# A change to a kernel

A Trainium2 kernel in raw Bass. Each change is traced through the code before it is run; then its result is given, and at the end why.

## The inputs

From the reference program:

~~~python
kernel_name = 'mk_flamingo_gated_d1_seqx_r8_c08aa6'
~~~

The reference program's inputs, by name, type and shape:

~~~text
x: float32 [128, 64, 128]
ctx_1024: float32 [128, 64, 128]
g_xattn: float32 [1]
g_ffn: float32 [1]
L0_ffn_router_w: float32 [8, 128]
L0_ffn_experts_bias: float32 [8]
L0_ffn_w1: float32 [8, 128, 256]
L0_ffn_w3: float32 [8, 128, 256]
L0_ffn_w2: float32 [8, 256, 128]
L0_ffn_sw1: float32 [1, 128, 256]
L0_ffn_sw3: float32 [1, 128, 256]
L0_ffn_sw2: float32 [1, 256, 128]
~~~

## The kernel

This version passes the check below. Parts that the changes do not touch are left out, as marked.

~~~python
import concourse.bass as bass
from concourse import mybir
from contextlib import ExitStack
def gated_attention_moe(nc, x, ctx_in, g_xattn, g_ffn, router_w, experts_bias, w1, w3, w2, sw1, sw3, sw2, out):
    fp32 = mybir.dt.float32
    bf16 = mybir.dt.bfloat16
    i32 = mybir.dt.int32
    ALU = mybir.AluOpType
    ACT = mybir.ActivationFunctionType
    X = mybir.AxisListType.X
    P = 128
    B, S, D = x.shape
    NH = 16
    HD = D // NH
    E, _, H = w1.shape
    HC = H // P
    K = 2
    T = 8
    TILE = [4, 8, 8, 8, 8, 8, 8, 8, 4]
    CHUNKS = len(TILE)
    OFF = [sum(TILE[:c]) for c in range(CHUNKS + 1)]
# ... lines 22 to 24 left out
    NEG = -1e30
    DW = D + 2
    SETS = [[0, 1, 2, 3], [4, 5, 6, 7], [8]]
    SET = {c: u for u, cs in enumerate(SETS) for c in cs}
    LAST = [cs[-1] for cs in SETS]
    SPAN = 128
    IDLE = (E - 1) * SPAN + 96
    ROUND = 12582912.0
# ... lines 33 to 35 left out
    DONE = [sure(c) - (sure(c - 1) if c and SET[c - 1] == SET[c] else 0) for c in range(CHUNKS)]
    MOST = max(DONE)
    assert MOST <= P
    QUAD = 2
    PLAIN = range(CHUNKS - 3, CHUNKS)
    SCALED = OFF[PLAIN[0]] // 2
    LATE = {c: 2 * sum(TILE[a] for a in PLAIN if a < c) for c in PLAIN}
    BY_ACT = [range(1, 9), range(7)]
    def tiles_of(w, c, act):
        return sum(TILE[a] for a in range(c) if (a in BY_ACT[w]) == act)
    def chunks_of(w, c, act):
        return sum((a in BY_ACT[w]) == act for a in range(c))
    YR, WR, XG, XN, XT, PR, PV = 6, 8, 16, 3, 1, 3, 6
    WIDTH = [(NH - g) * HD for g in range(NH)]
    ADDED = [[g for g in range(1, 8, 2)] for c in range(CHUNKS)]
    SUMMED = [[g for g in range(NH) if g not in some] for some in ADDED]
    SUMMED_LOW = [max(g for g in some if g < NH // 2) for some in SUMMED]
    def sums_to(c, g):
        return sum(map(len, SUMMED[:c])) + sum(a <= g for a in SUMMED[c])
    def adds_to(c, g):
        return sum(map(len, ADDED[:c])) + sum(a <= g for a in ADDED[c])
    HALF_D = D // 2
    HEADS = [(0, NH // 2, NH // 2), (NH // 2, NH, NH)]
    RPAIRS = [(c, r, min(2, n - r)) for c, n in enumerate(DONE) for r in range(0, n, 2)]
    RPAIR = {(c, r + a): i for i, (c, r, w) in enumerate(RPAIRS) for a in range(w)}
    BLOCK = {(c, r): b for b, (c, r) in enumerate((c, r) for c, n in enumerate(DONE) for r in range(n))}
    BLOCKS = list(BLOCK)
    SPAIRS = [(c, t) for c in range(CHUNKS) for t in range(0, TILE[c], 2)]
    HALF = T // 2
    HALVES = [TILE[c] // HALF for c in range(CHUNKS)]
    HALVED = [OFF[c] // HALF for c in range(CHUNKS + 1)]
# ... lines 67 to 76 stand in the diff
              ('act', 'chain'): 0.2, ('act', 'again'): 6.3, ('act', 'sil'): -1.4, ('act', 'xrT'): 4.1,
              ('act', 'yr'): -1.8, ('pe', 'sums'): 1.3, ('pe', 'chain'): 2.6, ('pe', 'turn'): 2.0,
              ('pe', 'upR'): 4.5, ('pe', 'upS'): 5.2, ('pe', 'down'): 2.9}
# ... lines 80 to 91 stand in the diff
        free["sp"] = 12.
        streams = {}
        def put(engine, name, key, dur, deps):
            streams.setdefault((engine, name), []).append((key, dur, deps))
        def waits(*keys):
            return [(k, HOP) for k in keys if k is not None]
        for c in range(CHUNKS):
            u, last, n = SET[c], c in LAST, TILE[c]
            halves = range(HALVES[c])
# ... lines 101 to 107 left out
            else:
                put("dve", "ln1a", ("ln1a", c), share_of(c, .05, 2.2), landed)
                put("dve", "ln1a", ("mom1", c), share_of(c, .4, 1.2), waits(("inv1", c - 1) if c else None))
# ... lines 111 to 117 left out
            for h in range(2):
                put("dve", "scores", ("max", c, h), share_of(c, .07, .55 + .55 * h), [])
            for h in range(2):
                put("dve", "scores", ("sub", c, h), share_of(c, .07, .58 + .55 * h),
                    waits(("pv", c - 1, NH - 1) if c else None, ("sum", c - 1, 1) if c else None))
            put("act", "exp", ("exp", c), share_of(c, 2.7, 1.6), waits(("sub", c, 1)))
            def after(c, g):
                return ("add", c, g) if g in ADDED[c] else ("SUM", c, g)
            for g in range(NH):
                past = (c, g - PV) if g >= PV else (c - 1, g - PV + NH)
                put("dve", "values", ("pv", c, g), diagonal(c, g),
                    waits(("exp", c), after(*past) if past[0] >= 0 else None))
                for a in (g - 1, g) if g == NH - 1 else (g - 1,):
                    if a in ADDED[c]:
                        put("dve", "values", ("add", c, a), diagonal(c, a), waits(("pv", c, a)))
# ... lines 133 to 139 stand in the diff
            put("dve", "chain", ("att", c), share_of(c, .25, 1.1),
                waits(("SUM", c, SUMMED[c][-1]), ("sum", c, 1)) +
                ([] if c < 2 else waits(("xo", OFF[c - 1] // 2 - 1)) if c - 2 in PLAIN else [(("res", c - 2), 6.)]))
            put("dve", "chain", ("x1", c), share_of(c, .12, 1.17), waits(("load", c)))
            if c in BY_ACT[1]:
                for q in range(n // 2):
                    put("act", "chain", ("nsum2", c, q), 1.0, waits(("x1", c)))
                for q in range(n // 2):
                    put("act", "chain", ("nsq2", c, q), 1.0 + .25 * (q == 0) + .25 * (2 * q + 2 == n), waits(("inv2", c - 1) if c else None))
            else:
                put("dve", "chain", ("ln2a", c), share_of(c, .05, 2.2), [])
                put("dve", "chain", ("mom2", c), share_of(c, .4, 1.2), waits(("inv2", c - 1) if c else None))
            summed = ("nsq2", c, n // 2 - 1) if c in BY_ACT[1] else ("mom2", c)
            put("pool", "inv2", ("inv2", c), 2.4, waits(summed, ("ln2c", c - 2, TILE[c - 2] // 2 - 1) if c > 1 else None))
            free_xn = []
            if c >= XN:
                free_xn = [(("scatter", c - XN, K * TILE[c - XN] // QUAD - 1), 3.)]
            for h in halves:
                put("act", "chain", ("ln2b", c, h), 1.6, waits(("inv2", c)) + free_xn)
            for h in halves:
                put("pe", "chain", ("turn", c, h), .6, waits(("ln2b", c, h), ("att", c)))
                put("act", "chain", ("turned", c, h), .6,
                    waits(("turn", c, h), ("upS", OFF[c - XT + 1] // 2 - 1) if c >= XT else None))
# ... lines 163 to 180 stand in the diff
                    put("dve", "mix", ("mix", c, h), share_of(c, .2, 1.28), [(("back", c), 5.), (("xo", OFF[c + 1] // 2 - 1), HOP)])
            else:
                put("pool", "residual", ("res", c), 1.3, waits(("xo", OFF[c + 1] // 2 - 1), ("ln2c", c, n // 2 - 1)))
                for k in range(K):
                    put("pool", "gather", ("acc", c, k), 1.6, [(("acc", c, 0), 5.)] if k else [(("res", c), 6.)] + [(("post", FINAL[u]), 3.)] + ([(("acc", c - 2, 1), 5.)] if c > 1 else []))
            put("sp", "result", ("result", c), .5,
# ... lines 187 to 193 stand in the diff
            put("pe", "turn", ("tr", i), .2 * w, [(("block", BLOCK[c, r + w - 1]), 3.2)] + waits(("xrT", i - 1) if i else None))
            put("act", "xrT", ("xrT", i), .19 + .08 * w, waits(("tr", i), ("upR", i - 3) if i >= 3 else None))
            put("pe", "upR", ("upR", i), 1.0 * w, [(("block", BLOCK[c, r + w - 1]), 3.8)] + waits(("xrT", i)))
            put("pool", "post", ("post", i), 1.35 * w, waits(("yr", i)))
        for j, (c, t) in enumerate(SPAIRS):
            put("pe", "upS", ("upS", j), 2.0, waits(("turned", c, HALVES[c] - 1)))
        def begin(engine, key, deps):
            if key[0] in ("upR", "upS") and len(seq) >= 2:
                deps = deps + waits(("eo", len(seq) - 2))
# ... lines 203 to 208 left out
        while any(streams.values()):
            best, heads = None, {}
            for (engine, name), tasks in streams.items():
                if tasks:
                    key, dur, deps = tasks[0]
                    at = begin(engine, key, deps)
                    if at is not None:
                        heads.setdefault(engine, []).append((at, name, key, dur))
            for engine, some in heads.items():
                soonest = min(h[0] for h in some)
                pick = min((h for h in some if h[0] <= soonest + AHEAD.get(h[1], .01)),
                           key=lambda h: (URG[engine, h[1]], h[0]))
                if best is None or pick[0] < best[1][0]:
                    best = engine, pick
            engine, (at, name, key, dur) = best
            streams[engine, name].pop(0)
            ends[key] = free[engine] = at + dur
            if key[0] in ("upR", "upS"):
# ... lines 227 to 230 left out
                put("act", "sil", ("sil", n), .06 + .25 * w, waits(key, ("eo", n - 2) if n >= 2 else None))
                put("dve", "eo", ("eo", n), .08 + .29 * w, waits(("sil", n), ("down", n - 2) if n >= 2 else None))
                put("pe", "down", ("down", n), .52 * w, waits(("eo", n), ("evac", n - 1) if n else None))
                if kind == "R":
                    put("act", "yr", ("yr", i), .33 * w, waits(("down", n)) + ([(("post", i - YR), 3.)] if i >= YR else []))
                elif i < SCALED:
                    put("act", "scaled", ("xo", i), .45, waits(("down", n)))
                else:
                    put("dve", "xo", ("xo", i), .48, waits(("down", n)))
# ... lines 240 to 257 left out
    def need(eng, sem, count):
        if count > 0:
            eng.wait_ge(sem, count)
# ... lines 261 to 264 left out
    rows_in = nc.dram_tensor("rows_in", [E * SPAN * P, DW], fp32, kind="Internal").ap()
# ... lines 266 to 274 left out
    with stack:
# ... lines 276 to 285 left out
        bias = sb("bias", [P, E])
        rev = sb("rev", [P, E])
        slot = sb("slot", [P, 1])
# ... lines 289 to 291 left out
        zero = sb("zero", [P, 2])
# ... lines 293 to 297 left out
        xt = sb("xt", [P, 2, T, D])
# ... lines 299 to 320 left out
        lg = sb("lg", [P, T, E])
        lg2 = sb("lg2", [P, T, E])
        eq = sb("eq", [P, T, E])
        key = sb("key", [P, T, E])
        oh = sb("oh", [P, K, T, E])
        mask = sb("mask", [P, T, E], bf16)
        m12 = sb("m12", [P, K, T])
        kk = sb("kk", [P, K, T])
        dd = sb("dd", [P, 2, T])
        posf = sb("posf", [P, T, E])
        posm = sb("posm", [P, K, T, E])
        posr = sb("posr", [P, K, T])
        idx = sb("idx", [P, 2, K, T], i32)
        cur = sb("cur", [P, E])
        front = sb("front", [P, E + 1])
        ahead = sb("ahead", [P, E])
        avail = sb("avail", [P, E])
        prefix = sb("prefix", [P, E + 1])
        origin = sb("origin", [P, E + 1])
        step = sb("step", [P, E])
        passed = sb("passed", [P, E])
        gone = sb("gone", [P, 1])
        upto = sb("upto", [P, E + 1])
        taken = sb("taken", [P, E])
        ones8 = sb("ones8", [P, E])
        table = sb("table", [P, CHUNKS], i32)
        rest = sb("rest", [P, len(SETS), E], i32)
        xr = sb("xr", [P, XG, DW])
        wq = sb("wq", [P, WR, 2 * H])
        xrT = sb("xrT", [P, 3, 2 * P])
        sil = sb("sil", [P, 2, HC, 2 * P])
        eo = sb("eo", [P, 2, HC, 2 * P])
        yr = sb("yr", [P, YR, 2, D])
        xo = sb("xo", [P, OFF[CHUNKS], D])
        ps_o = pb("ps_o", [P, T * D])
        ps_g = [pb(f"ps_g{n}", [P, 2, HC, 2 * P]) for n in range(2)]
        ps_r = pb("ps_r", [P, 512])
        ps_y = pb("ps_y", [P, 512])
        OUT = ps_o[:, :].rearrange("p (h t d) -> p h t d", h=2, t=T)
        TURN = ps_o[:, :].rearrange("p (t d) -> p t d", t=T)
        LOGIT = ps_o[:, 0:T * E].rearrange("p (t e) -> p t e", t=T)
        RANK = ps_o[:, T * E:2 * T * E].rearrange("p (t e) -> p t e", t=T)
# ... lines 363 to 369 stand in the diff
        s_sc = [s["sc0"], s["sc1"]]
        s_xl = [sem(f"s_xl{j}") for j in range(XG)]
        s_wq = [sem(f"s_wq{j}") for j in range(WR)]
        s_ys = [sem(f"s_ys{j}") for j in range(YR)]
        s_acc = [sem(f"s_acc{h}") for h in range(2)]
        s_back = {c: sem(f"s_back{c}") for c in PLAIN}
# ... lines 376 to 386 left out
        def final_posts(c):
            return [(j, max(i for i in range(FINAL[SET[c]] + 1) if i % YR == j)) for j in range(YR)]
# ... lines 389 to 393 left out
        def _(sp):
            def load(c):
# ... lines 396 to 399 left out
                sp.dma_start(xt[:, h, 0:TILE[c]], tokens(x_f, c)).then_inc(s_in[h], 16)
                sp.dma_start(ct[:, h, 0:TILE[c]], tokens(c_f, c)).then_inc(s_ct[h], 16)
            def block_in(b):
# ... lines 403 to 405 left out
                if r == 0:
                    sp.wait_ge(s["tab"], c + 1)
                at = sp.value_load(table[r:r + 1, c:c + 1], min_val=0, max_val=E * SPAN - 1)
                if b >= WR and (b == WR or RPAIR[BLOCKS[b - WR]] > RPAIR[BLOCKS[b - WR - 1]]):
                    sp.wait_ge(s["gu"], PLACE["R", RPAIR[BLOCKS[b - WR]]] + 1)
                sp.dma_start(wq[:, b % WR], wall[bass.ds(at >> 7, 1)].rearrange("e p h -> p (e h)")).then_inc(s_wq[b % WR], 16)
                if r == 0:
                    sp.wait_ge(s_sc[c % 2], SCATTERED[c])
                    if c in LAST:
                        sp.wait_ge(s["zeroed"], 16 * (1 + E * (SET[c] + 1)))
                if b >= XG and (b == XG or RPAIR[BLOCKS[b - XG]] > RPAIR[BLOCKS[b - XG - 1]]):
                    before = RPAIR[BLOCKS[b - XG]]
# ... lines 418 to 424 stand in the diff
            def back(c):
                sp.wait_ge(s["o"], sums_to(CHUNKS - 1, NH))
                for j, last in final_posts(c):
                    sp.wait_ge(s_ys[j], 16 * posted(last))
                for k in range(K):
                    sp.dma_start(late(c, k).rearrange("p t d -> p (t d)"), results_of(c, k)).then_inc(s_back[c], 16)
            def result(c):
                if c in PLAIN:
                    sp.wait_ge(s["mix"], 4 * (c - PLAIN[0] + 1))
                else:
                    sp.wait_ge(s_acc[c % 2], 16 * K * (c // 2 + 1))
                sp.dma_start(tokens(o_f, c), xo[:, OFF[c]:OFF[c + 1]]).then_inc(s["out"], 16)
            load(0)
            sp.dma_start(rw[:], router_w).then_inc(s["small"], 16)
            sp.dma_start(bias[:], experts_bias.partition_broadcast(P)).then_inc(s["small"], 16)
# ... lines 440 to 451 left out
            sp.dma_start(rows_in[IDLE * P:(IDLE + E) * P].rearrange("(n p) d -> p n d", p=P),
                         empty[:].unsqueeze(1).broadcast_to([P, E, DW])).then_inc(s["zeroed"], 16)
# ... lines 454 to 464 left out
            sp.wait_ge(s["out"], 16 * (CHUNKS + 1))
        @block.gpsimd
        def _(pool):
# ... lines 468 to 471 left out
            nc.gpsimd.memset(ones8[:], 1.0).then_inc(s["cst"], 1)
            nc.gpsimd.memset(prefix[:], 0.0).then_inc(s["cst"], 1)
            nc.gpsimd.memset(mhalf[:], -0.5).then_inc(s["cst"], 1)
            nc.gpsimd.memset(zero[:], 0.0).then_inc(s["cst"], 1)
# ... lines 476 to 484 left out
            nc.gpsimd.memset(front[:, E:E + 1], float(IDLE)).then_inc(s["cst"], 1)
            pool.wait_ge(s["ident0"], 3)
            nc.gpsimd.iota(empty_i[:, D + 1:DW], pattern=[[1, 1]], base=TRASH, channel_multiplier=1).then_inc(s["ident"], 1)
# ... lines 488 to 507 left out
            def scatter(c, q):
                n = TILE[c]
                if q == 0:
                    if c >= XN:
                        pool.wait_ge(s_sc[(c - XN) % 2], SCATTERED[c - XN])
                    nc.gpsimd.iota(xn2_i[:, c % XN, :, 0:n, D + 1], pattern=[[n * P, K], [1, n]], base=K * OFF[c] * P,
                                   channel_multiplier=n).then_inc(s["dest"], 1)
                    if c > 1:
                        pool.wait_ge(s_sc[c % 2], SCATTERED[c - 2])
                    pool.wait_ge(s["pos"], c + 1)
                    pool.wait_ge(s["share"], K * (c + 1))
                    pool.wait_ge(s["xnc"], OFF[c + 1])
                    pool.wait_ge(s["dest"], c + 1)
                    if SET[c] and c == SETS[SET[c]][0]:
                        pool.wait_ge(s["zeroed"], 16 * (1 + E * SET[c]))
# ... lines 523 to 529 left out
            def post(i):
                c, r, w = RPAIRS[i]
                pool.wait_ge(s["yev"], i + 1)
# ... lines 533 to 536 left out
            def residual(c):
                pool.wait_ge(s["scaled"], OFF[c + 1] // 2)
                pool.wait_ge(s["x1"], c + 1)
                need(pool, s["res"], 16 * c)
                pool.dma_start(xo[:, OFF[c]:OFF[c + 1]].rearrange("p t d -> p (t d)"),
                               x1[:, c % 2, 0:TILE[c]].rearrange("p t d -> p (t d)"), accum_op=ALU.add).then_inc(s["res"], 16)
            def accumulate(c, k):
                if k == 0:
                    pool.wait_ge(s["res"], 16 * (c + 1))
# ... lines 546 to 562 left out
        def _(dve):
            nc.vector.memset(sc[:], NEG).then_inc(s["route"], 1)
            dve.wait_ge(s["cst"], 11)
            dve.wait_ge(s["ident"], 3)
            dve.wait_ge(s["route"], 1)
            R0 = 1
            def norm_stats(w, c):
                src = xt if w == 0 else x1
# ... lines 571 to 576 left out
                for t in range(TILE[c]):
                    nc.vector.bn_stats(stats[w][:, t, :], src[:, c % 2, t, :]).then_inc(s[f"stats{w}"], 1)
            def moment(w, c):
# ... lines 580 to 585 left out
                nc.vector.tensor_scalar(ve[w][:, 0:n], moments[w][:, 0:n, 1], EPS, None, ALU.add).then_inc(s[f"nmean{w}"], 1)
                nc.vector.tensor_scalar(nmean[w][:, 0:n], moments[w][:, 0:n, 0], -1.0, None, ALU.mult)\
                    .then_inc(s[f"nmean{w}"], 1)
            def over_e(ap):
                return ap.unsqueeze(2).broadcast_to([P, ap.shape[1], E])
            def attend(name, m, g):
                n = TILE[m]
                ch = ct[:, m % 2, 0:n]
                if name in ("max", "sub", "sum"):
                    lo, hi, wide = HEADS[g]
                    part = (slice(None), slice(0, n), slice(lo, hi), slice(0, wide))
                    some = (slice(None), slice(0, n), slice(lo, hi))
                if name == "qk":
                    if g < NH:
# ... lines 600 to 603 left out
                        nc.vector.tensor_tensor(tiled(diag(prod, PR, m, g), n), xn1[:, 0:n, g * HD:], ch[:, :, 0:WIDTH[g]],
                                                ALU.mult).then_inc(s["qk"], 1)
                    if g > 0:
                        dve.wait_ge(s["qk"], NH * m + g)
                        nc.vector.tensor_reduce(sc[:, 0:n, g - 1:NH, g - 1], paired(diag(prod, PR, m, g - 1), n), X,
                                                ALU.add).then_inc(s["score"], 1)
                elif name == "max":
                    dve.wait_ge(s["score"], NH * (m + 1))
                    nc.vector.reduce_max(mx[some], sc[part], X).then_inc(s["mx"], 1)
                elif name == "sub":
                    dve.wait_ge(s["mx"], 2 * m + g + 1)
                    need(dve, s["pv"], NH * m)
                    nc.vector.tensor_tensor(ex[part], sc[part],
                                            mx[some].unsqueeze(3).broadcast_to([P, n, hi - lo, wide]),
                                            ALU.subtract).then_inc(s["sub"], 1)
                elif name == "sum":
                    dve.wait_ge(s["exp"], 2 * m + g + 1)
                    nc.vector.reduce_sum(sm[some], ex[part], X).then_inc(s["sum"], 1)
                    if g == 1:
                        dve.wait_ge(s["sum"], 2 * m + 2)
                        nc.vector.reciprocal(rs[:, 0:n], sm[:, 0:n]).then_inc(s["rs"], 1)
                elif name == "pv":
                    if g == 0:
                        dve.wait_ge(s["exp"], 2 * m + 2)
                    if NH * m + g >= PV:
                        c0, g0 = divmod(NH * m + g - PV, NH)
                        if g0 in ADDED[c0]:
                            dve.wait_ge(s["add"], adds_to(c0, g0))
                        else:
                            dve.wait_ge(s["o"], sums_to(c0, g0))
                    nc.vector.tensor_tensor(paired(diag(pv, PV, m, g), n),
                                            ex[:, 0:n, g:NH, g].unsqueeze(3).broadcast_to([P, n, NH - g, HD]),
                                            by_head(ch)[:, :, 0:NH - g, :], ALU.mult).then_inc(s["pv"], 1)
            def add(m, g):
                n = TILE[m]
# ... lines 639 to 660 stand in the diff
                        nc.vector.tensor_scalar(half_tg[:, 0:1], tg[:, 1:2], -0.5, None, ALU.mult).then_inc(s["halves"], 1)
                        nc.vector.tensor_scalar(half_tg[:, 1:2], tg[:, 1:2], 0.5, None, ALU.mult).then_inc(s["halves"], 1)
                    dve.wait_ge(s["rs"], c + 1)
                    if c > 1 and c - 2 in PLAIN:
                        dve.wait_ge(s["sh"], OFF[c - 1] // 2 - SCALED)
                    elif c > 1:
                        dve.wait_ge(s["res"], 16 * (c - 1))
                    for half in range(2):
                        some = slice(half * NH // 2, (half + 1) * NH // 2)
                        dve.wait_ge(s["o"], sums_to(c, (NH // 2 - 1, NH)[half]))
                        nc.vector.tensor_tensor(by_head(x1[:, h, 0:n])[:, :, some], by_head(OUT[:, half, 0:n]),
                                                rs[:, 0:n, some].unsqueeze(3).broadcast_to([P, n, NH // 2, HD]), ALU.mult)\
                            .then_inc(s["att"], 1)
                elif unit == "x1":
                    dve.wait_ge(s["att"], 2 * (c + 1))
                    nc.vector.scalar_tensor_tensor(x1[:, h, 0:n], x1[:, h, 0:n], tg[:, 0:1], xt[:, h, 0:n], ALU.mult,
# ... lines 677 to 732 stand in the diff
                if n >= 2 and not on_pe(("down", n - 2), up_unit(n)):
                    dve.wait_ge(s["y"], n - 1)
                nc.vector.tensor_tensor(eo[:, n % 2, :, 0:w], sil[:, n % 2, :, 0:w], ps_g[n % 2][:, 1, :, 0:w],
                                        ALU.mult).then_inc(s["eo"], 1)
            def shared(j):
                c, t = SPAIRS[j]
                dve.wait_ge(s["y"], PLACE["S", j] + 1)
                nc.vector.scalar_tensor_tensor(xo[:, OFF[c] + t:OFF[c] + t + 2], tiled(ps_y[:, 0:2 * D], 2), tg[:, 1:2],
                                               x1[:, c % 2, t:t + 2], ALU.mult, ALU.add).then_inc(s["sh"], 1)
            def mix(c, h):
                m, n = 4 * (c - PLAIN[0]) + 2 * h, TILE[c]
                part = slice(h * n // 2, (h + 1) * n // 2)
                dve.wait_ge(s_back[c], 16 * K)
                nc.vector.tensor_tensor(late(c, 0)[:, part], late(c, 0)[:, part], late(c, 1)[:, part], ALU.add)\
                    .then_inc(s["mix"], 1)
                dve.wait_ge(s["sh"], OFF[c + 1] // 2 - SCALED)
                dve.wait_ge(s["mix"], m + 1)
                whole = xo[:, OFF[c] + part.start:OFF[c] + part.stop]
                nc.vector.tensor_tensor(whole, whole, late(c, 0)[:, part], ALU.add)\
                    .then_inc(s["mix"], 1)
            for unit in ORDER["dve"]:
                if unit[0] == "ln1a":
                    norm_stats(0, unit[1])
                elif unit[0] in ("mom1", "mom2"):
                    moment(int(unit[0] == "mom2"), unit[1])
                elif unit[0] in ("qk", "max", "sub", "sum", "pv"):
                    attend(*unit)
                elif unit[0] == "add":
                    add(*unit[1:])
                elif unit[0] == "eo":
# ... lines 763 to 770 stand in the diff
                    finish(*unit)
        @block.scalar
        def _(act):
            act.dma_start(gate[:, 0:1], g_xattn.partition_broadcast(P)).then_inc(s["gates"], 16)
            act.dma_start(gate[:, 1:2], g_ffn.partition_broadcast(P)).then_inc(s["out"], 16)
            act.wait_ge(s["gates"], 16)
            act.wait_ge(s["out"], 16)
            nc.scalar.activation(tg[:], gate[:], ACT.Tanh).then_inc(s["tanh"], 1)
            act.wait_ge(s["rwt"], 1)
            nc.scalar.copy(rwT[:], ps_r[:, 0:E]).then_inc(s["rwtc"], 1)
            def normalise(w, c, ts, copy=0):
                dst = xn1[:] if w == 0 else xn2[:, c % XN, copy, :, 0:D]
                src = xt if w == 0 else x1
                act.wait_ge(s[f"shift{w}"], c + 1)
                for t in ts:
                    nc.scalar.activation(dst[:, t], src[:, c % 2, t], ACT.Identity, bias=shift[w][:, c % 2, t:t + 1],
                                         scale=rstd[w][:, c % 2, t:t + 1]).then_inc(s["xnc" if copy else f"xn{w}"], 1)
            def summed(w, c, q):
                src = xt if w == 0 else x1
# ... lines 790 to 794 left out
                for t in range(2 * q, 2 * q + 2):
                    nc.scalar.activation(junk[w][:, t], src[:, c % 2, t], ACT.Copy, accum_out=sums[w][:, t:t + 1]).then_inc(s[f"sum{w}"], 1)
            def squared(w, c, q):
                src, n = xt if w == 0 else x1, TILE[c]
                if q == 0:
                    act.wait_ge(s[f"sum{w}"], tiles_of(w, c + 1, True))
                    need(act, s[f"shift{w}"], c)
# ... lines 802 to 810 left out
            def finish(unit, c, q=0):
# ... lines 812 to 814 left out
                elif unit == "exp":
                    for g, (lo, hi, wide) in enumerate(HEADS):
                        act.wait_ge(s["sub"], 2 * c + g + 1)
                        part = (slice(None), slice(0, TILE[c]), slice(lo, hi), slice(0, wide))
                        nc.scalar.activation(ex[part], ex[part], ACT.Exp, scale=SCALE).then_inc(s["exp"], 1)
# ... lines 820 to 827 left out
                elif unit == "turned":
                    if c >= XT:
                        act.wait_ge(s["gu"], PLACE["S", OFF[c - XT + 1] // 2 - 1] + 1)
                    act.wait_ge(s["xnt"], OFF[c] + HALF * (q + 1))
                    part = slice(q * HALF, (q + 1) * HALF)
                    nc.scalar.copy(xnT[:, c % XT, part], TURN[:, part]).then_inc(s["xntc"], 1)
                elif unit == "tanh":
                    act.wait_ge(s["d"], c + 1)
                    need(act, s["share"], K * c)
                    nc.scalar.activation(dd[:, 1, 0:TILE[c]], dd[:, 0, 0:TILE[c]], ACT.Tanh, scale=0.5).then_inc(s["th"], 1)
                elif unit == "share":
                    if c == 0:
                        act.wait_ge(s["halves"], 2)
                    act.wait_ge(s["th"], c + 1)
                    for k in range(K):
                        nc.scalar.activation(xn2[:, c % XN, k, 0:TILE[c], D], dd[:, 1, 0:TILE[c]], ACT.Identity,
                                             bias=half_tg[:, 1:2], scale=half_tg[:, k:k + 1]).then_inc(s["share"], 1)
            def gated(n):
                w = P * rows_of(n)
                act.wait_ge(s["gu"], n + 1)
                nc.scalar.activation(sil[:, n % 2, :, 0:w], ps_g[n % 2][:, 0, :, 0:w], ACT.Silu).then_inc(s["sil"], 1)
            def turned(i):
                c, r, w = RPAIRS[i]
                act.wait_ge(s["xt"], i + 1)
                if i >= 3 and not on_pe(("upR", i - 3), ("tr", i)):
                    act.wait_ge(s["gu"], PLACE["R", i - 3] + 1)
                nc.scalar.copy(xrT[:, i % 3, 0:w * P], ps_r[:, 0:w * P]).then_inc(s["turned"], 1)
            def scaled(j):
                c, t = SPAIRS[j]
                act.wait_ge(s["y"], PLACE["S", j] + 1)
                nc.scalar.activation(xo[:, OFF[c] + t:OFF[c] + t + 2], tiled(ps_y[:, 0:2 * D], 2), ACT.Copy, scale=tg[:, 1:2])\
                    .then_inc(s["scaled"], 1)
            def results(i):
                c, r, w = RPAIRS[i]
                act.wait_ge(s["y"], PLACE["R", i] + 1)
                need(act, s_ys[i % YR], 16 * posted(i - YR) if i >= YR else 0)
# ... lines 864 to 866 left out
                last.then_inc(s["yev"], 1)
            for unit in ORDER["act"]:
                if unit[0] == "sil":
                    gated(unit[1])
                elif unit[0] == "xrT":
                    turned(unit[1])
                elif unit[0] == "yr":
                    results(unit[1])
                elif unit[0] == "xo":
                    scaled(unit[1])
# ... lines 877 to 883 left out
        def _(pe):
            pe.wait_ge(s["ident"], 3)
            pe.wait_ge(s["cst"], 11)
            pe.wait_ge(s["small"], 32)
            nc.tensor.transpose(ps_r[:, 0:E], rw[:], ident[0:E, 0:E]).then_inc(s["rwt"], 1)
            pe.wait_ge(s["rwtc"], 1)
# ... lines 890 to 896 stand in the diff
                    pe.wait_ge(s["pv"], NH * m + g + 1)
                products = tiled(diag(pv, PV, m, g), TILE[m])
                split = max(HALF_D - g * HD, 0)
                if split:
                    last = nc.tensor.matmul(OUT[:, 0, 0:TILE[m], g * HD:], ident[:], products[:, :, 0:split],
                                            start=(g == 0), stop=(g == SUMMED_LOW[m]))
                last = nc.tensor.matmul(OUT[:, 1, 0:TILE[m], max(g * HD - HALF_D, 0):], ident[:], products[:, :, split:],
# ... lines 904 to 910 left out
            def logit(c):
                pe.wait_ge(s["xntc"], HALVED[c + 1])
                for t in range(TILE[c]):
                    last = nc.tensor.matmul(LOGIT[:, t], xnT[:, c % XT, t], rwT[:], start=True, stop=True)
                last.then_inc(s["logit"], 1)
            def rank(c):
                n = TILE[c]
                pe.wait_ge(s["mask"], c + 1)
                nc.tensor.matmul(RANK[:, 0:n], below[:], mask[:, 0:n], start=True, stop=False)
                for d in range(1, n):
                    nc.tensor.matmul(RANK[:, d:n], ones[:], mask[:, 0:n - d], start=False, stop=(d == n - 1))
                for t in range(n):
                    last = nc.tensor.matmul(COUNT, ones[:], mask[:, t], start=(t == 0), stop=(t == n - 1))
                last.then_inc(s["rank"], 1)
            def turn_rows(i):
# ... lines 926 to 931 left out
                last.then_inc(s["xt"], 1)
            def up_shared(j):
# ... lines 934 to 939 left out
                if n >= 2 and not on_pe(("down", n - 2), ("upS", j)):
                    pe.wait_ge(s["eo"], n - 1)
# ... lines 942 to 944 left out
                last.then_inc(s["gu"], 1)
            def up_routed(i):
                c, r, w = RPAIRS[i]
                n = PLACE["R", i]
                if i + 1 == len(RPAIRS) or not on_pe(("tr", i + 1), ("upR", i)):
                    pe.wait_ge(s["turned"], i + 1)
                if n >= 2 and not on_pe(("down", n - 2), ("upR", i)):
                    pe.wait_ge(s["eo"], n - 1)
# ... lines 953 to 959 left out
                last.then_inc(s["gu"], 1)
            which = {}
            def look_up(i):
                c, r, w = RPAIRS[i]
                if r == 0:
                    pe.wait_ge(s["tab"], c + 1)
                for a in range(w):
                    which[c, r + a] = pe.value_load(table[r + a:r + a + 1, c:c + 1], min_val=0, max_val=E * SPAN - 1) >> 7
            def down(n):
                kind, i = SEQ[n]
                pe.wait_ge(s["eo"], n + 1)
                if n > 0:
                    past, j = SEQ[n - 1]
                    if past == "S" and j < SCALED:
                        pe.wait_ge(s["scaled"], j + 1)
                    elif past == "S":
                        pe.wait_ge(s["sh"], j + 1 - SCALED)
                    else:
                        pe.wait_ge(s["yev"], j + 1)
# ... lines 979 to 1029 left out
~~~

## The check

Each version is built for the chip and then run in the instruction-level simulator with its race detector on. The run must end, and the outputs must be finite and agree with the reference within bounds. A version can fail by a data race, a semaphore race, a deadlock, NaN or inf, wrong values, a read of memory that it has not written, or a refusal by the build. The simulator fills memory that was never written with NaN and refuses most reads of bytes that still belong to an earlier tile.

## Change 1, to the kernel above

~~~diff
--- before.py
+++ after.py
@@ -67,10 +67,14 @@
     FINAL = {u: RPAIR[LAST[u], DONE[LAST[u]] - 1] for u in range(len(SETS))}
     def posted(i):
         return sum(w for j, (c, r, w) in enumerate(RPAIRS[:i + 1]) if j % YR == i % YR)
+    TOPS, POSS, TABLE = 14, 4, 8
+    PLACED = 11
+    TABS = [PLACED * c for c in range(CHUNKS + 1)]
+    URGENT = (0, 1, CHUNKS - 2, CHUNKS - 1)
     def planned():
         URG = {('sp', 'load'): 2.4, ('sp', 'result'): 3.3, ('sp', 'block'): 7.0, ('sp', 'zero'): 3.9,
               ('sp', 'back'): 0.5, ('dve', 'ln1a'): 5.8, ('dve', 'scores'): 4.1, ('dve', 'values'): -0.4,
-              ('dve', 'sum'): -0.4, ('dve', 'chain'): -0.3, ('dve', 'eo'): -1.0, ('dve', 'xo'): -1.9,
+              ('dve', 'sum'): -0.4, ('dve', 'chain'): -0.3, ('dve', 'slow'): -0.2, ('dve', 'eo'): -1.0, ('dve', 'xo'): -1.9,
               ('dve', 'mix'): -0.6, ('dve', 'tab'): 1.1, ('pool', 'inv1'): 4.9, ('pool', 'inv2'): 1.3,
               ('pool', 'scatter'): 1.1, ('pool', 'post'): 6.1, ('pool', 'gather'): 5.8, ('act', 'nsum'): 5.4,
               ('act', 'scaled'): 0.3, ('pool', 'residual'): 2.5, ('act', 'ln1b'): -1.0, ('act', 'exp'): 4.9,
@@ -80,12 +84,14 @@
         AHEAD = {'tr': 0.8, 'sil': 0.4, 'eo': 0.2, 'upR': 3.0, 'inv2': 0.4, 'scatter': 0, 'down': 0, 'upS': 1.5,
                 'scores': 1.5, 'gather': 0, 'block': 0, 'chain': 0.4, 'turn': 0, 'post': 3.0, 'back': 3.0, 'exp': 0,
                 'ln1b': 0.4, 'sums': 0, 'inv1': 0.2, 'sum': 0.4, 'ln1a': 1.5, 'residual': 0.8, 'result': 0.8,
-                'values': 0.4, 'tab': 0, 'xrT': 3.0}
+                'values': 0.4, 'tab': 0, 'slow': 0, 'xrT': 3.0}
         HOP = .15
         def diagonal(c, g):
             return TILE[c] * WIDTH[g] / 960 + .06
         def summing(c, g):
             return sum(max(.3, w * TILE[c] * .00172 + .05) for w in ((HALF_D, WIDTH[g] - HALF_D) if g < NH // 2 else (WIDTH[g],)) if w)
+        def chain_of(c):
+            return "chain" if c in URGENT else "slow"
         def share_of(c, fixed, whole):
             return fixed + whole * TILE[c] / T
         ends, free, order, seq = {}, {}, {}, []
@@ -133,7 +139,7 @@
                 if g in SUMMED[c]:
                     put("pe", "sums", ("SUM", c, g), summing(c, g),
                         waits(("add", c, g + 1) if g + 1 in ADDED[c] else ("pv", c, g), ("att", c - 1) if c else None,
-                              ("tab", c - 1) if c else None))
+                              ("tab", c - 1, 0) if c else None))
             for h in range(2):
                 put("dve", "sum", ("sum", c, h), share_of(c, .1 + .1 * h, .65 + 1.35 * h),
                     waits(("exp", c), ("att", c - 1) if c else None))
@@ -163,18 +169,22 @@
             put("pe", "chain", ("logit", c), share_of(c, .05, 1.9), waits(("turned", c, HALVES[c] - 1)))
             for q in range(n // 2):
                 put("act", "again", ("ln2c", c, q), .8, waits(("inv2", c)) + free_xn)
-            put("dve", "chain", ("top1", c), share_of(c, 1.1, .4), waits(("logit", c)))
-            put("dve", "chain", ("top2", c), share_of(c, 1.4, .45), [])
-            put("act", "chain", ("tanh", c), .25, waits(("top2", c)))
-            put("act", "chain", ("share", c), .45, free_xn)
-            put("pe", "chain", ("rank", c), share_of(c, .15, .28), waits(("top2", c)))
-            put("dve", "chain", ("pos", c), share_of(c, .8, .5), waits(("rank", c)))
-            put("dve", "tab", ("tab", c), 2.5, waits(("pos", c)))
+            for i in range(TOPS):
+                put("dve", chain_of(c), ("top", c, i), .065 + .067 * n / T, (waits(("logit", c)) if i == 0 else
+                    [(("top", c, i - 1), .12)]) + (waits(("tab", c - 1, 0), ("pos", c - 1, POSS - 1)) if i == 0 and c else []))
+            put("act", "chain", ("tanh", c), .25, waits(("top", c, TOPS - 1)))
+            put("act", "chain", ("share", c), .55, free_xn)
+            put("pe", "chain", ("rank", c), share_of(c, .13, .28), waits(("top", c, TOPS - 2)))
+            for i in range(POSS):
+                put("dve", chain_of(c), ("pos", c, i), .065 + .1 * n / T, [(("pos", c, i - 1), .12)] if i else
+                    waits(("rank", c), ("tab", c - 1, PLACED - 1) if c else None))
+            for i in range(PLACED):
+                put("dve", "tab", ("tab", c, i), .08, [(("tab", c, i - 1), .12)] if i else waits(("pos", c, 0)))
             if last:
-                put("sp", "zero", ("zero", u), 8.8, waits(("tab", c)))
+                put("sp", "zero", ("zero", u), 8.8, waits(("tab", c, PLACED - 1)))
             for q in range(K * n // QUAD):
                 put("pool", "scatter", ("scatter", c, q), (1.0 if q == 0 else 0) + 1.45 * QUAD,
-                    waits(("pos", c), ("share", c), ("ln2c", c, n // 2 - 1)))
+                    waits(("pos", c, POSS - 1), ("share", c), ("ln2c", c, n // 2 - 1)))
             if c in PLAIN:
                 put("sp", "back", ("back", c), 1.0, [(("post", FINAL[u]), 3.)] + waits(("SUM", CHUNKS - 1, SUMMED[-1][-1])))
                 for h in range(2):
@@ -187,7 +197,7 @@
                 waits(("mix", c, 1)) if c in PLAIN else [(("acc", c, 1), 5.)])
         for b, (c, r) in enumerate(BLOCKS):
             put("sp", "block", ("block", b), 1.5,
-                waits(("tab", c), ("zero", SET[c]) if c in LAST else None) + [(("scatter", c, K * TILE[c] // QUAD - 1), 2.)] +
+                waits(("tab", c, TABLE), ("zero", SET[c]) if c in LAST else None) + [(("scatter", c, K * TILE[c] // QUAD - 1), 2.)] +
                 (waits(("upR", RPAIR[BLOCKS[b - WR]])) if b >= WR else []) +
                 ([(("post", RPAIR[BLOCKS[b - XG]]), 2.5)] if b >= XG else []))
         for i, (c, r, w) in enumerate(RPAIRS):
@@ -363,7 +373,7 @@
         COUNT = ps_o[:, 2 * T * E:2 * T * E + E]
         names = ("small w wall cst ident0 ident gates tanh rwt rwtc in0 in1 ct0 ct1 stats0 stats1 moments0 moments1 nmean0 nmean1 rstd0 rstd1 shift0 "
                  "shift1 xn0 xn1 qk scatter_pause score mx sub exp sum rs pv o att x1 add xnt xntc xnc logit "
-                 "route d th share mask rank pos dest tab rest zeroed sc0 sc1 gu sil eo y xt turned yev sh mix out halves sum0 sum1 mean0 mean1 sq0 sq1 ve0 ve1 scaled res").split()
+                 "route d th share mask rank pos dest tab tabs zeroed sc0 sc1 gu sil eo y xt turned yev sh mix out halves sum0 sum1 mean0 mean1 sq0 sq1 ve0 ve1 scaled res").split()
         s = {n: sem("s_" + n) for n in names}
         s_in = [s["in0"], s["in1"]]
         s_ct = [s["ct0"], s["ct1"]]
@@ -418,7 +428,7 @@
                     sp.wait_ge(s_ys[before % YR], 16 * posted(before))
                 sp.dma_start(xr[:, b % XG], rows_in[bass.ds(at * P, P)]).then_inc(s_xl[b % XG], 16)
             def zero(u):
-                sp.wait_ge(s["rest"], u + 1)
+                sp.wait_ge(s["tabs"], TABS[LAST[u]] + 9)
                 for e in range(E):
                     at = sp.value_load(rest[0:1, u, e:e + 1], min_val=0, max_val=(E * SPAN - 1) * P)
                     sp.dma_start(rows_in[bass.ds(at, P)], empty[:]).then_inc(s["zeroed"], 16)
@@ -639,22 +649,11 @@
                 dve.wait_ge(s["pv"], NH * m + g + 1)
                 into = tiled(diag(pv, PV, m, g - 1), n)[:, :, HD:]
                 nc.vector.tensor_tensor(into, into, tiled(diag(pv, PV, m, g), n), ALU.add).then_inc(s["add"], 1)
-            LINKS = 12
-            PLACED = 14
+            CHAIN = 15
             def finish(unit, c):
                 h = c % 2
                 n = TILE[c]
                 tiles = slice(0, n)
-                base = R0 + (LINKS + PLACED) * c
-                def link(ins, n):
-                    ins.then_inc(s["route"], 1)
-                    dve.wait_ge(s["route"], base + n)
-                def top(k, src):
-                    link(nc.vector.reduce_max(m12[:, k, 0:n], src[:, 0:n], X), 2 + 6 * k)
-                    link(nc.vector.tensor_tensor(eq[:, 0:n], src[:, 0:n], over_e(m12[:, k, 0:n]), ALU.is_equal), 3 + 6 * k)
-                    link(nc.vector.tensor_tensor(key[:, 0:n], eq[:, 0:n], rev[:].unsqueeze(1).broadcast_to([P, n, E]), ALU.mult), 4 + 6 * k)
-                    link(nc.vector.reduce_max(kk[:, k, 0:n], key[:, 0:n], X), 5 + 6 * k)
-                    link(nc.vector.tensor_tensor(oh[:, k, tiles], key[:, 0:n], over_e(kk[:, k, 0:n]), ALU.is_equal), 6 + 6 * k)
                 if unit == "att":
                     if c == 0:
                         dve.wait_ge(s["tanh"], 1)
@@ -677,56 +676,96 @@
                                                    ALU.add).then_inc(s["x1"], 1)
                 elif unit == "ln2a":
                     norm_stats(1, c)
-                elif unit == "top1":
+            def top(c, i):
+                n = TILE[c]
+                tiles = slice(0, n)
+                dve.wait_ge(s["route"], R0 + CHAIN * c + min(i, 12))
+                if i == 0:
                     if c == 0:
                         dve.wait_ge(s["small"], 32)
                     dve.wait_ge(s["logit"], c + 1)
-                    link(nc.vector.tensor_tensor(lg[:, 0:n], LOGIT[:, 0:n], bias[:].unsqueeze(1).broadcast_to([P, n, E]), ALU.add), 1)
-                    top(0, lg)
-                elif unit == "top2":
-                    link(nc.vector.scalar_tensor_tensor(lg2[:, 0:n], oh[:, 0, tiles], NEG, lg[:, 0:n], ALU.mult, ALU.add), 7)
-                    top(1, lg2)
-                    nc.vector.tensor_tensor(mask[:, tiles], oh[:, 0, tiles], oh[:, 1, tiles], ALU.add).then_inc(s["mask"], 1)
+                    made = nc.vector.tensor_tensor(lg[:, 0:n], LOGIT[:, 0:n], bias[:].unsqueeze(1).broadcast_to([P, n, E]), ALU.add)
+                elif i == 6:
+                    made = nc.vector.scalar_tensor_tensor(lg2[:, 0:n], oh[:, 0, tiles], NEG, lg[:, 0:n], ALU.mult, ALU.add)
+                elif i == 12:
+                    made = nc.vector.tensor_tensor(mask[:, tiles], oh[:, 0, tiles], oh[:, 1, tiles], ALU.add)
+                    made.then_inc(s["mask"], 1)
+                    return
+                elif i == 13:
                     need(dve, s["th"], c)
                     nc.vector.tensor_tensor(dd[:, 0, 0:n], m12[:, 1, 0:n], m12[:, 0, 0:n], ALU.subtract).then_inc(s["d"], 1)
-            def place(unit, c):
-                n, base = TILE[c], R0 + (LINKS + PLACED) * c + LINKS
-                def link(ins, n):
-                    ins.then_inc(s["route"], 1)
-                    dve.wait_ge(s["route"], base + n)
-                if unit == "pos":
+                    return
+                else:
+                    k, step_ = divmod(i - 1, 6)
+                    src = lg2 if k else lg
+                    if step_ == 0:
+                        made = nc.vector.reduce_max(m12[:, k, 0:n], src[:, 0:n], X)
+                    elif step_ == 1:
+                        made = nc.vector.tensor_tensor(eq[:, 0:n], src[:, 0:n], over_e(m12[:, k, 0:n]), ALU.is_equal)
+                    elif step_ == 2:
+                        made = nc.vector.tensor_tensor(key[:, 0:n], eq[:, 0:n], rev[:].unsqueeze(1).broadcast_to([P, n, E]), ALU.mult)
+                    elif step_ == 3:
+                        made = nc.vector.reduce_max(kk[:, k, 0:n], key[:, 0:n], X)
+                    else:
+                        made = nc.vector.tensor_tensor(oh[:, k, tiles], key[:, 0:n], over_e(kk[:, k, 0:n]), ALU.is_equal)
+                made.then_inc(s["route"], 1)
+            def pos(c, i):
+                n = TILE[c]
+                dve.wait_ge(s["route"], R0 + CHAIN * c + 12 + i)
+                if i == 0:
                     dve.wait_ge(s["rank"], c + 1)
-                    link(nc.vector.tensor_tensor(posf[:, 0:n], RANK[:, 0:n], cur[:].unsqueeze(1).broadcast_to([P, n, E]),
-                                                 ALU.add), 1)
-                    link(nc.vector.tensor_tensor(posm[:, :, 0:n], oh[:, :, 0:n],
-                                                 posf[:, 0:n].unsqueeze(1).broadcast_to([P, K, n, E]), ALU.mult), 2)
-                    link(nc.vector.reduce_sum(posr[:, :, 0:n], posm[:, :, 0:n], X), 3)
+                    need(dve, s["tabs"], TABS[c])
+                    nc.vector.tensor_tensor(posf[:, 0:n], RANK[:, 0:n], cur[:].unsqueeze(1).broadcast_to([P, n, E]),
+                                            ALU.add).then_inc(s["route"], 1)
+                elif i == 1:
+                    nc.vector.tensor_tensor(posm[:, :, 0:n], oh[:, :, 0:n],
+                                            posf[:, 0:n].unsqueeze(1).broadcast_to([P, K, n, E]), ALU.mult).then_inc(s["route"], 1)
+                elif i == 2:
+                    nc.vector.reduce_sum(posr[:, :, 0:n], posm[:, :, 0:n], X).then_inc(s["route"], 1)
+                else:
                     if c > 1:
                         dve.wait_ge(s_sc[c % 2], SCATTERED[c - 2])
                     nc.vector.tensor_scalar(idx[:, c % 2, :, 0:n], posr[:, :, 0:n], float(P), None, ALU.mult).then_inc(s["pos"], 1)
-                    return
-                link(nc.vector.tensor_tensor(cur[:], cur[:], COUNT, ALU.add), 4)
-                part = (0.5 if c in LAST else -0.5) * (P - 1) / P
-                link(nc.vector.scalar_tensor_tensor(ahead[:], cur[:], part, front[:, 0:E], ALU.add, ALU.subtract), 5)
-                link(nc.vector.tensor_scalar(avail[:], ahead[:], ROUND, ROUND, ALU.add, ALU.subtract), 6)
-                link(nc.vector.tensor_tensor_scan(prefix[:, 1:E + 1], ones8[:], avail[:], 0.0, ALU.mult, ALU.add), 7)
-                link(nc.vector.tensor_tensor(origin[:], front[:], prefix[:], ALU.subtract), 8)
-                link(nc.vector.tensor_tensor(step[:], origin[:, 1:E + 1], origin[:, 0:E], ALU.subtract), 9)
-                link(nc.vector.scalar_tensor_tensor(passed[:], prefix[:, 1:E + 1], slot[:, 0:1], step[:], ALU.is_le, ALU.mult), 10)
-                link(nc.vector.reduce_sum(gone[:], passed[:], X), 11)
-                nc.vector.tensor_scalar(table[:, c:c + 1], gone[:], origin[:, 0:1], slot[:, 0:1], ALU.add, ALU.add)\
-                    .then_inc(s["tab"], 1)
-                if c in LAST:
-                    nc.vector.tensor_scalar(rest[:, SET[c]], cur[:], float(P), None, ALU.mult).then_inc(s["rest"], 1)
-                    link(nc.vector.tensor_tensor(front[:, 0:E], front[:, 0:E], avail[:], ALU.add), 12)
-                    dve.wait_ge(s["rest"], SET[c] + 1)
-                    nc.vector.tensor_copy(cur[:], front[:, 0:E]).then_inc(s["route"], 1)
-                    nc.vector.tensor_copy(taken[:], avail[:]).then_inc(s["route"], 1)
-                    dve.wait_ge(s["route"], base + 14)
-                else:
-                    link(nc.vector.tensor_scalar(upto[:], prefix[:], float(DONE[c]), None, ALU.min), 12)
-                    link(nc.vector.tensor_tensor(taken[:], upto[:, 1:E + 1], upto[:, 0:E], ALU.subtract), 13)
-                    link(nc.vector.tensor_tensor(front[:, 0:E], front[:, 0:E], taken[:], ALU.add), 14)
+            def tab(c, i):
+                if i == 0:
+                    dve.wait_ge(s["route"], R0 + CHAIN * c + 13)
+                else:
+                    dve.wait_ge(s["tabs"], TABS[c] + i)
+                if i == 0:
+                    made = nc.vector.tensor_tensor(cur[:], cur[:], COUNT, ALU.add)
+                elif i == 1:
+                    part = (0.5 if c in LAST else -0.5) * (P - 1) / P
+                    made = nc.vector.scalar_tensor_tensor(ahead[:], cur[:], part, front[:, 0:E], ALU.add, ALU.subtract)
+                elif i == 2:
+                    made = nc.vector.tensor_scalar(avail[:], ahead[:], ROUND, ROUND, ALU.add, ALU.subtract)
+                elif i == 3:
+                    made = nc.vector.tensor_tensor_scan(prefix[:, 1:E + 1], ones8[:], avail[:], 0.0, ALU.mult, ALU.add)
+                elif i == 4:
+                    made = nc.vector.tensor_tensor(origin[:], front[:], prefix[:], ALU.subtract)
+                elif i == 5:
+                    made = nc.vector.tensor_tensor(step[:], origin[:, 1:E + 1], origin[:, 0:E], ALU.subtract)
+                elif i == 6:
+                    made = nc.vector.scalar_tensor_tensor(passed[:], prefix[:, 1:E + 1], slot[:, 0:1], step[:], ALU.is_le, ALU.mult)
+                elif i == 7:
+                    made = nc.vector.reduce_sum(gone[:], passed[:], X)
+                elif i == 8:
+                    nc.vector.tensor_scalar(table[:, c:c + 1], gone[:], origin[:, 0:1], slot[:, 0:1], ALU.add, ALU.add)\
+                        .then_inc(s["tab"], 1)
+                    if c in LAST:
+                        made = nc.vector.tensor_scalar(rest[:, SET[c]], cur[:], float(P), None, ALU.mult)
+                    else:
+                        made = nc.vector.tensor_scalar(upto[:], prefix[:], float(DONE[c]), None, ALU.min)
+                elif i == 9:
+                    if c in LAST:
+                        made = nc.vector.tensor_tensor(front[:, 0:E], front[:, 0:E], avail[:], ALU.add)
+                    else:
+                        made = nc.vector.tensor_tensor(taken[:], upto[:, 1:E + 1], upto[:, 0:E], ALU.subtract)
+                else:
+                    if c in LAST:
+                        made = nc.vector.tensor_copy(cur[:], front[:, 0:E])
+                    else:
+                        made = nc.vector.tensor_tensor(front[:, 0:E], front[:, 0:E], taken[:], ALU.add)
+                made.then_inc(s["tabs"], 1)
             def inner(n):
                 w = P * rows_of(n)
                 dve.wait_ge(s["sil"], n + 1)
@@ -763,8 +802,12 @@
                     inner(unit[1])
                 elif unit[0] == "xo":
                     shared(unit[1])
-                elif unit[0] in ("pos", "tab"):
-                    place(*unit)
+                elif unit[0] == "top":
+                    top(*unit[1:])
+                elif unit[0] == "pos":
+                    pos(*unit[1:])
+                elif unit[0] == "tab":
+                    tab(*unit[1:])
                 elif unit[0] == "mix":
                     mix(*unit[1:])
                 else:
@@ -890,7 +933,7 @@
             def attend(m, g):
                 if g == 0 and m > 0:
                     pe.wait_ge(s["att"], 2 * m)
-                    pe.wait_ge(s["tab"], m)
+                    pe.wait_ge(s["tabs"], TABS[m - 1] + 1)
                 if g + 1 in ADDED[m]:
                     pe.wait_ge(s["add"], adds_to(m, g + 1))
                 else:
~~~

### Trace

1. The diff by hunk.
- Constants: `TOPS, POSS, TABLE = 14, 4, 8`, `PLACED = 11`, `TABS[c] = 11*c`, `URGENT = (0, 1, 7, 8)`; new planner stream `slow`.
- Planner: `top1/top2/pos/tab` split into `("top", c, i)`, `("pos", c, i)`, `("tab", c, i)`; dependencies of `SUM`, `zero`, `scatter`, `block` renamed.
- Semaphores: `rest` out, `tabs` in.
- SP `zero(u)` waits `tabs >= TABS[LAST[u]] + 9`.
- DVE: `top`, `pos`, `tab` as single-instruction units, except `tab` at i = 8, which issues two; `CHAIN = 15` on `route`; the copy into `taken` at LAST chunks is dropped.
- DVE dispatch extended.
- PE `attend` waits `tabs >= TABS[m-1] + 1` in place of `tab >= m`.

2. Counts on `route`. The memset gives 1 = R0. Per chunk `top` 0..11 increment (12), `top` 12 and 13 return early, `pos` 0..2 increment (3): 15 = CHAIN. Chunk 0: `top(0,0)` waits 1, `top(0,11)` waits 12 and makes 13, `top(0,12)` and `(0,13)` wait 13, `pos(0,0)` waits 13 and makes 14, `pos(0,3)` waits 16. `top(1,0)` waits 16. Chunk 8: starts at 121, ends at 136. `tab(c,0)` waits `1 + 15c + 13`, the increment of `pos(c,0)`. The step mapping: i = 1..5 gives k = 0, steps 0..4; i = 7..11 gives k = 1, steps 0..4. Counts agree.

3. Counts on `tabs`. Each of i = 0..10 reaches `made.then_inc(s["tabs"], 1)`: 11 a chunk. `tab(c,i)` waits `11c + i`; `pos(c,0)` waits `11c`. `zero(0)` waits 33 + 9 = 42, which is the `rest` write at i = 8 of chunk 3; `zero(2)` waits 97. Both semaphores have the DVE as sole incrementer, in chain order, so each value has one meaning.

4. Does the planner place units so that DVE waits can be met? `top(c,0)` depends on `("pos", c-1, 3)`; `pos(c,0)` on `("tab", c-1, 10)`; `tab(c,0)` on `("pos", c, 0)`; each later i on i − 1. `att(c+1)` in stream `chain` needs `SUM`, which needs `("tab", c, 0)`, reachable through `slow` and `tab`. No cycle appears. The unprinted `sb`, `ORDER` lines are not judged.

5. PSUM `ps_o`. `LOGIT`, `RANK`, `COUNT` lie at its start and alias `OUT` and `TURN`. PE `attend(m, 0)` now waits for `tab(m-1,0)`, the reader of `COUNT`. That unit waited `route` for `pos(m-1,0)`, the reader of `RANK`, and the chain from `top(m-1,0)` covers `LOGIT`. No later `tab` step touches PSUM, so the PE overwrite is closed by `pe.wait_ge(s["tabs"], TABS[m - 1] + 1)`. `rank(c)` waits `mask >= c+1`, after `top(c,12)`, which waited on the `LOGIT` read.

6. `cur`, `front`, `prefix`. `tab(c,0)` writes `cur` after `pos(c,0)` read it (`route` wait). `pos(c+1,0)` reads `cur` after `tabs >= 11(c+1)`. `tab(c+1,0)` waits on `pos(c+1,0)`, which waited the whole previous table chain. At LAST, i = 10 writes `cur` after waiting `tabs` + 10, past the `rest` read at i = 8. `taken` at non-LAST chunks is written at i = 9 before its read at i = 10; the dropped copy has no printed reader.

7. The writes at i = 8 of `tab`. The `table` instruction reads `gone`, `origin`, `slot` and increments only `s["tab"]`. Next writers: `origin` at `tab(c+1,4)`, `gone` at `tab(c+1,7)`. Does any wait carry completion of that read? The DVE never waits on `tab`. Previously PE waited `tab >= m`, and the DVE learned it through `o`; that wait is removed. What remains: the increment of `tabs` comes from the instruction issued directly after on the same engine, and `tab(c,9)` waits on it. The Trainium skill, page "PSUM — Partial Sum Buffer", states that the VectorE queue is strict FIFO; the page "VectorE: DVE Perf Modes" states that the next op does not start until the pipe empties, and warns that this does not make a same-engine read-after-write safe. Here the hazard is write-after-read, with a completion wait on a later same-engine instruction between. The order rests on in-order completion, not on a direct wait.

8. `oh` and `mask`. `top(c,12)` reads `oh`, increments `mask`; PE `rank` waits it, `pos(c,0)` waits `rank`, so `top(c+1,5)` writing `oh` comes after. `mask` is rewritten at `top(c+1,12)` after `rank(c)` was awaited. `pos(c,1)` reads `oh` before `route` reaches `1 + 15(c+1)`. Closed by the `route` wait of `top(c+1,0)`.

9. `m12` and `dd`. `top(c,13)` reads `m12` after `route >= 13 + 15c`, and increments `d` only. `top(c+1,1)` rewrites `m12[:, 0]`. Is the read complete? `top(c,13)` precedes `pos(c,0)` in one stream, and `top(c+1,0)` waits on `pos(c,2)`, a later DVE instruction. A cross path also exists where ACT `tanh(c)` waits `d >= c+1` and later ACT work (`xntc` of chunk c+1) gates `logit(c+1)`: the ACT stream `chain` orders `tanh(c)` before `turned(c+1)`. That closes it. `dd[:, 0]` is guarded by `need(dve, s["th"], c)`.

10. `posr` and `idx`. `pos(c,3)` reads `posr`, increments `pos`. `pos(c+1,2)` rewrites `posr`. `top(c+1,0)` is placed after `pos(c,3)` by the planner dependency, and later units wait on its `route` increment, so again a later same-engine completion lies between. `idx` keeps its `s_sc` wait.

11. The shortened PE wait and `table`. `look_up` and `block_in` still wait `tab >= c+1` at `r == 0`. `look_up` blocks PE until `tab(c,8)`. Can this stall the DVE in a cycle? PE units `tr`/`upR` depend on `("block", b)`, which depends on `("tab", c, 8)`; where `look_up` is called is in lines left out. If it sits with `tr` or `upR`, the plan's time order keeps it acyclic. `table[:, c]` has one column per chunk, `rest[:, u]` one per set, so neither is overwritten.

12. Other waits against the plan. `zero` depends on `("tab", c, 10)`, later than the wait at + 9. `top(c,13)` waits `th >= c`; `tanh(c-1)` precedes `turned(c)` in the ACT `chain` stream, and `logit(c)` gates `top(c,0)`. `pos(c,3)` waits scatter c − 2 with no direct planner edge; `ln2b(c)` depends only on scatter c − 3, so an altered schedule could put Pool `scatter(c-2)` behind `inv2` work needing the DVE; scatter is ready long before, two chunks back. Operands and shapes are unchanged from the old instructions; the semaphore count is unchanged.

13. Weighing. All counts agree, the PSUM reuse and `cur` chain are closed by printed waits, and the arithmetic is identical. The riskiest access is the rewrite of `origin` and `gone` after the `table` read, now closed by `dve.wait_ge(s["tabs"], TABS[c] + i)` on the following instruction and by later waits of that kind; a strict detector could flag it as a race. A schedule-dependent deadlock ranks second. The forecast is a pass.

Verdict before the run: it passes the check (chance of passing: 66 in 100).

### Result

The version failed with a data race.

~~~text
RaceCondition: Single-core race (core 0)
WRITE(rows_in) without proper synchronization with prior op WRITE(rows_in) that updates s_zeroed to 160, but this WRITE only waited on s_zeroed >= 144. Both are SDMA packets (numbered per (queue, engine) ring, over the whole run, in the order their producers registered them): prior is packets on HWDGE queue of SP (qSPDynamicHW) engines 0,1,2,3,4,5,6,7,8,9,10,11,12,13,14,15 (#222 on engine 0); current is packets on HWDGE queue of SP (qSPDynamicHW) engines 0,1,2,3,4,5,6,7,8,9,10,11,12,13,14,15 (#238 on engine 0): the two DMAs spray these bytes over their engines differently (or the simulator doe [cut]
Prior Instruction I-2441 :  SP DMACopy out=[dt.float32@rows_in_set:R[SP_tmp_2439][[130, 128], [1, 130]], R64[SP_bcreg1_lo:SP_bcreg1_hi]] in=[dt.float32@empty_set:[[130, 128], [1, 130]], R64[SP_bcreg1_lo:SP_bcreg1_hi]] queue=qSPDynamicHW mode=Copy oob_is_err=True cce_op=AluOpType.bypass single_packet=False ant_dge_precooked=True  update:S[s_zeroed]+=16
Current Instruction I-2650 :  SP DMACopy out=[dt.float32@rows_in_set:R[SP_tmp_2648][[130, 128], [1, 130]], R64[SP_bcreg1_lo:SP_bcreg1_hi]] in=[dt.float32@empty_set:[[130, 128], [1, 130]], R64[SP_bcreg1_lo:SP_bcreg1_hi]] queue=qSPDynamicHW mode=Copy oob_is_err=True cce_op=AluOpType.bypass single_packet=False ant_dge_precooked=True  update:S[s_zeroed]+=16
~~~

## Trying a fix

The wait behind 144 is likely `16 * (1 + E * (SET[c] + 1))` in `block_in` at chunk 3, so E is 8. Each `zero(u)` adds 8 increments of 16. The prior write, which raises `s_zeroed` to 160, is the first DMA of `zero(1)`; the current, later one is likely from `zero(2)`. Both fill P rows from `cur`; chunk 8's few rows per expert let the spans overlap. SP waits for 272 only in `block_in` of chunk 7, and `zero` itself has no wait on `zeroed`. The split `top`, `pos` and `tab` units, with chunks 7 and 8 in `URGENT`, likely moved `zero(2)` before that block. The repair must complete all earlier fills before the next set's first one. A wait inside `zero` does so under every plan; moving planner units would not. The message is cut at the spraying remark.

~~~diff
--- before.py
+++ after.py
@@ -430,4 +430,5 @@
             def zero(u):
                 sp.wait_ge(s["tabs"], TABS[LAST[u]] + 9)
+                sp.wait_ge(s["zeroed"], 16 * (1 + E * u))
                 for e in range(E):
                     at = sp.value_load(rest[0:1, u, e:e + 1], min_val=0, max_val=(E * SPAN - 1) * P)
~~~

The new wait asks for 16, 144 and 272, exactly the increments issued before each `zero(u)`, so later fills cannot overtake earlier ones. It also stops increments of `zero(2)` from standing in for those counted by the waits at 272. SP waits only on its own earlier DMAs, which need nothing further, so no deadlock arises. A race hidden behind this one, in the new order of scatters and block reads, remains the main risk. Chance of passing: 82 in 100.

The patched version passed the check.

The pass confirms that the missing order was between one set's fills and the next set's. The wait cures the fault; the patched version was not run on a chip. It gives up the overlap of `zero(2)` with fills of `zero(1)` still in flight. The role given to `URGENT` and to the moved units is a guess at the left-out `ORDER`. A planner edge that puts `zero(2)` after the `r == 0` block of chunk 7 is another place, through its wait for 272.

## Why change 1 failed

The deciding rule comes from the Trainium skill, "DMA: Bandwidth & Descriptors": one queue does not order DMA writes, only the full completion count does. Before the change, the `r == 0` block of chunk 7 likely stood ahead of `zero(2)` on SP, so the wait on `zeroed` in `block_in` protected the fills. No planner edge forces that order.

The two copies need not write identical bytes. The iota into `empty_i[:, D + 1:DW]` has `base=TRASH` and `channel_multiplier=1`, so the rows of `empty` (of which `empty_i` appears to be the integer view) differ in that column, and the two ranges may start at different rows. Whether this alone changes a result on a chip was not run. By that page, moreover, in the failing version increments from `zero(2)` could fill the waits for 272 before `zero(1)` has landed (not run).

The trace in hindsight. Step 12 reached the place and stopped: "`zero` depends on `("tab", c, 10)`, later than the wait at + 9." Step 3 likewise counted only the `tabs` wait (42 and 97, both right). No step listed the writers of `rows_in` or the waits on `zeroed`.

The planner gives `("zero", u)` only a `tab` dependency, while `block` also waits on `upR` and `post` and can lag. The resulting order could not be computed from the printed lines, but the missing edge could be seen.

Step 13 forecast a pass, which was wrong, and ranked the `origin`/`gone` rewrite of step 7 as the riskiest access. The patched version keeps it unchanged, and the check did not object. The counts in step 2 hold.

To carry over. When a change alters a planner that sets the order of units on a queue, list the DMAs, on that queue and on others, that touch the same bytes with at least one of them writing, or that share a semaphore. Where two such accesses can overlap and the earlier one is a write, check that in the new order a wait for its full completion count comes before the later one. Where they share a semaphore, check that no later increment can stand in for one that a wait counts. A wait inside the unit, or a planner edge to a unit that waits, keeps this under every plan; a wait in another unit holds only while the plan keeps that unit between them.
